# A change to a kernel

A Trainium2 kernel in raw Bass. Each change is traced through the code before it is run; then its result is given, and at the end why.

## The inputs

The reference program's inputs, by name, type and shape:

~~~text
x: float32 [2, 64, 64, 256]
L0_conv_Wq: float32 [256, 256]
L0_conv_Wk: float32 [256, 256]
L0_conv_Wv1: float32 [256, 256]
L0_conv_Wv2: float32 [256, 256]
L0_conv_Wo: float32 [256, 256]
L0_conv_ln_agg_g: float32 [256]
L0_conv_ln_agg_b: float32 [256]
L0_conv_W1: float32 [256, 512]
L0_conv_b1: float32 [512]
L0_conv_W2: float32 [512, 256]
L0_conv_b2: float32 [256]
L0_conv_ln_out_g: float32 [256]
L0_conv_ln_out_b: float32 [256]
L1_conv_mh_in_w: float32 [1160, 256]
L1_conv_mh_conv_w: float32 [640, 1, 4]
L1_conv_mh_conv_b: float32 [640]
L1_conv_mh_dt_bias: float32 [8]
L1_conv_mh_A_log: float32 [8]
L1_conv_mh_D: float32 [8]
L1_conv_mh_norm_w: float32 [512]
L1_conv_mh_out_w: float32 [256, 512]
L1_conv_mv_in_w: float32 [1160, 256]
L1_conv_mv_conv_w: float32 [640, 1, 4]
L1_conv_mv_conv_b: float32 [640]
L1_conv_mv_dt_bias: float32 [8]
L1_conv_mv_A_log: float32 [8]
L1_conv_mv_D: float32 [8]
L1_conv_mv_norm_w: float32 [512]
L1_conv_mv_out_w: float32 [256, 512]
L1_conv_fc_w: float32 [256, 1024]
L1_conv_fc_b: float32 [256]
~~~

## The kernel

This version passes the check below. Parts that the changes do not touch are left out, as marked.

~~~python
from contextlib import ExitStack
import concourse.bass as bass
from concourse import mybir
F32 = mybir.dt.float32
F32R = mybir.dt.float32r
ALU = mybir.AluOpType
ACT = mybir.ActivationFunctionType
AX_X = mybir.AxisListType.X
P = 128
BANK = 512
B, N, E = 2, 64, 256
H = 8
DK = E // H
PAIRS = H // 2
TOK = B * N * N
KT = E // P
F = 2 * E
FT = F // P
STRIPS = 4
STRIP_D = DK // STRIPS
SPLIT = (("hi", "hi"), ("lo", "hi"), ("hi", "lo"))
# ... lines 22 to 33 left out
CHUNK = 512
TT = CHUNK // P
SEQS = CHUNK // L
NCHUNK = TOK // CHUNK
A_LOG_MAX = 80.0
def need(eng, sem, value):
    if isinstance(value, int) and value <= 0:
        return
    eng.wait_ge(sem, value)
def need_apart(eng, passed, *waits):
    for sem, value in waits:
        need(eng, sem, value)
    eng.sem_inc(passed, 1)
class Tools:
    def __init__(self, nc, ctx, tag):
        self.nc, self.ctx, self.tag = nc, ctx, tag
    def sb(self, name, shape, dt=F32):
        return self.ctx.enter_context(self.nc.sbuf_tensor(f"{self.tag}_{name}", shape, dt))
    def banks(self, n=8):
        return [self.ctx.enter_context(self.nc.psum_tensor(f"{self.tag}_bank{i}", [P, BANK], F32)) for i in range(n)]
    def sem(self, name):
        return self.nc.alloc_semaphore(name=f"{self.tag}_{name}")
class Chain:
    def __init__(self, eng, sem, base=0):
        self.eng, self.sem, self.base, self.n = eng, sem, base, 0
# ... lines 59 to 65 left out
    def link(self, ins):
        self.mark(ins)
        self.wait()
# ... lines 69 to 73 left out
def block_attention(nc, x, W, qk_dram, v_dram, out_dram):
# ... lines 75 to 90 left out
    with ExitStack() as ctx:
        t_ = Tools(nc, ctx, "att")
        sb, sem = t_.sb, t_.sem
        bank = t_.banks(NB)
        X_ = [ctx.enter_context(nc.psum_tensor(f"att_x{u}", [P, BANK], F32)) for u in range(2)]
        v2ps = ctx.enter_context(nc.psum_tensor("att_v2ps", [P, 3 * BANK], F32))
# ... lines 97 to 105 left out
            wqk_ = {n: e_.sb(f"wqk_{n}", [P, 2, KT, E], F32R) for n in ("hi", "lo")}
            qk = [e_.sb(f"qk{u}", [P, 4, CHUNK]) for u in range(2)]
        att = [sb("att0", [P, B * N, N])]
# ... lines 109 to 114 left out
            wv_ = {n: e_.sb(f"wv_{n}", [P, KT, 2 * E], F32R) for n in ("hi", "lo")}
            xT = {n: [e_.sb(f"xT{u}_{n}", [P, KT, CHUNK], F32R) for u in range(2)] for n in ("hi", "lo")}
# ... lines 117 to 129 left out
        qk_w_loaded, v_w_loaded, w_split = sem("qk_w_loaded"), sem("v_w_loaded"), sem("w_split")
# ... lines 131 to 143 left out
        part = [v2ps[:, u * BANK:(u + 1) * BANK] for u in range(3)]
# ... lines 145 to 167 left out
        def _(sp):
# ... lines 169 to 177 left out
            def load_k(n, c):
                need(sp, scored, n * NG + (c - 1) * (KL // LB))
                for b in range(B):
                    for h2 in range(2):
                        lo = (2 * b + h2) * DK
# ... lines 183 to 189 left out
            def load_v1(c, half):
                for h2 in range(2):
                    sp.dma_start(v1[half][h2 * N:(h2 + 1) * N, :, :],
                                 v1_dram[c // 2, c % 2, h2][:, half * (N // 2):(half + 1) * (N // 2)])\
                        .then_inc(v1_loaded[half], 16)
            def store(c, e):
                pr, b = c // 2, c % 2
                sp.wait_ge(o_copied, c * N + (e + 1) * EB)
                rows = out_dram[pr * 2 * DK:(pr + 1) * 2 * DK, b * N * N + e * EB * N:b * N * N + (e + 1) * EB * N]
                for d8 in range(STRIP_D):
                    sp.dma_start(rows.rearrange("(x d) (i j) -> d x i j", d=STRIP_D, i=EB)[d8],
                                 ev[e % 2][d8:P:16, :, d8 * N:(d8 + 1) * N]).then_inc(o_stored[e % 2], 16)
# ... lines 202 to 260 left out
        PIECES = [(lo, min(lo + BANK // N, DD)) for lo in range(0, DD, BANK // N)]
# ... lines 262 to 273 left out
        def _(pool):
# ... lines 275 to 279 left out
            def norm(n, k):
                pool.wait_ge(inverted, n * NK + k + 1)
                v = raw[:, k * JK:(k + 1) * JK, :, :]
                pool.tensor_tensor(v, v, rinv[:, k * JK:(k + 1) * JK, :].unsqueeze(3).broadcast_to((P, JK, 2, N)),
                                   ALU.mult).then_inc(normed, 1)
            for t in range(XN):
                for e in range(2):
                    pool.wait_ge(qk_by[e], 2 * t + 2)
                pool.dma_start(qk_out[:, :, t * CHUNK:(t + 1) * CHUNK], qk[t % 2][:, :, :]).then_inc(qk_stored[t % 2], 16)
# ... lines 289 to 305 left out
        def _(dve):
# ... lines 307 to 311 left out
            def invert(n, k):
                js = slice(k * JK, (k + 1) * JK)
                dve.wait_ge(exped, n * NK + k + 1)
                if n == 0 or k >= SUMS_BY_ACT:
                    dve.tensor_reduce(rsum[:, js, :], raw[:, js, :, :], AX_X, ALU.add).then_inc(summed, 1)
# ... lines 317 to 322 left out
            def split_w(n):
                src, loaded, parts = ((wqk[:, :, :, :], qk_w_loaded, wqk_),
                                      (wv[:, :, :, :].rearrange("p k v n -> p k (v n)"), v_w_loaded, wv_))[n]
                hi, lo = (parts[h][:] for h in ("hi", "lo"))
                dve.wait_ge(loaded, 32)
                dve.tensor_copy(hi, src).then_inc(w_split, 1)
                dve.wait_ge(w_split, 2 * n + 1)
                dve.tensor_tensor(lo, src, hi, ALU.subtract).then_inc(w_split, 1)
            def xT_lo(u):
                if u < 2 * XN:
                    for k in range(KT):
                        dve.wait_ge(xT_hi_ready, 2 * u + k + 1)
                        dve.tensor_tensor(xT["lo"][u % 2][:, k, :], T_[u // XN][k], xT["hi"][u % 2][:, k, :],
                                          ALU.subtract).then_inc(xT_lo_ready, 1)
# ... lines 337 to 387 left out
        def _(pe):
# ... lines 389 to 417 left out
            def row(c, i):
# ... lines 419 to 453 left out
            def project_v(v, tile):
# ... lines 455 to 457 left out
                if v == 0:
                    pe.wait_ge(w_split, 4)
# ... lines 460 to 468 left out
            pe.wait_ge(w_split, 2)
# ... lines 470 to 484 left out
            for t in range(PAIRS * STEPS):
# ... lines 486 to 489 left out
                for i in (0, 1):
                    row(t // (N // 2), t % (N // 2) * 2 + i)
# ... lines 492 to 497 left out
        def _(act):
            act.wait_ge(w_zeroed, 2)
            def copy_scores(n, g):
# ... lines 501 to 503 left out
                act.activation(raw[:, :, :, g * LB:(g + 1) * LB],
                               X_[g % 2][:, :].rearrange("p (l h j) -> p j h l", l=LB, h=2), ACT.Copy, scale=-SCALE)\
                    .then_inc(s_copied, 1)
            def exps(n, j0, j1):
                for j in range(j0, j1):
                    if j % JK == 0:
                        act.wait_ge(least_found, n * NK + j // JK + 1)
                    for h in range(2):
                        a = raw[:, j, h, :]
                        if n == 0 or j >= SUMS_BY_ACT * JK:
                            ins = act.activation(a, a, ACT.Exp, scale=-1.0, bias=least[:, j, h:h + 1])
                        else:
                            ins = act.activation(a, a, ACT.Exp, scale=-1.0, bias=least[:, j, h:h + 1],
# ... lines 517 to 519 left out
            def copy_att(n, g):
# ... lines 521 to 524 left out
                act.activation(att[n % 2][:, :, g * JB:(g + 1) * JB],
                               X_[g % 2][:, :].rearrange("p (j m) -> p m j", j=JB), ACT.Copy).then_inc(t_copied, 1)
            def turn_v2_of_pool(c):
                act.wait_ge(v2_loaded, c * 32 + 32)
                need(act, av_by_pool, (c - 1) * (N // 2))
                act.activation(v2sb[c % 2][:, :, :], v2raw[:, DD:], ACT.Copy).then_inc(v2_in_sb, 1)
            def turn_v2(c, i):
# ... lines 532 to 537 left out
                lo, hi = PIECES[i]
                act.activation(v2d[:, lo:hi], v2raw[:, lo:hi], ACT.Copy).then_inc(v2_in_ps, 1)
            def build(c, k):
                half = k // 4
                if k % 4 == 0:
                    act.wait_ge(v1_loaded[half], c * 32 + 32)
                need(act, i_done, (c * 8 + k - 1) * WB)
                for h2 in range(2):
                    r = slice(h2 * N, (h2 + 1) * N)
                    act.activation(w[k % 2][r, :, :, h2 * 16:h2 * 16 + STRIP_D],
                                   v1[half][r, (k % 4) * WB:(k % 4 + 1) * WB, :]
                                   .rearrange("p i (s d) -> p i s d", s=STRIPS), ACT.Copy).then_inc(w_built, 1)
            def evict(c, i):
# ... lines 551 to 554 left out
                act.activation(ev[e % 2][:, i % EB, :], bank[(c * N + i) % NB][:, :], ACT.Copy).then_inc(o_copied, 1)
# ... lines 556 to 559 left out
            def xT_hi(u):
                if u < 2 * XN:
# ... lines 562 to 565 left out
                    for k in range(KT):
                        act.wait_ge(transposed, 2 * u + k + 1)
                        act.activation(xT["hi"][u % 2][:, k, :], T_[u // XN][k], ACT.Copy).then_inc(xT_hi_ready, 1)
            def evict_qk(t, m):
# ... lines 570 to 572 left out
                act.activation(qk[t % 2][:, m, :], Q_[(4 * t + m) % 6], ACT.Copy).then_inc(qk_by[0], 1)
            def evict_v(v, tile):
# ... lines 575 to 577 left out
                act.activation(vs[v % 2][:, tile, :], bank[(TT * v + tile) % NB][:, :], ACT.Copy).then_inc(v_by[0], 1)
# ... lines 579 to 622 left out
class Carried:
    def __init__(self, nc, ctx):
        t_ = Tools(nc, ctx, "dt")
        n = TOK // P
        self.win_hi = [t_.sb(f"win_hi{d}", [P, KT, DT0], F32R) for d in range(2)]
        self.win_lo = [t_.sb(f"win_lo{d}", [P, KT, DT0], F32R) for d in range(2)]
# ... lines 629 to 632 left out
def per_head(v, n):
    return v[:, :].unsqueeze(1).broadcast_to((P, n, NH))
def block_mlp(nc, x, attn_dram, W, x1, mamba, carried):
    with ExitStack() as ctx:
        t_ = Tools(nc, ctx, "mlp")
        sb, sem = t_.sb, t_.sem
        bank = t_.banks()
        WO_, HID_, OUT_ = bank[0:2], bank[2:6], bank[6:8]
        ORDER = (2, 3, 0, 1)
        HN = TOK // P // 2
        ident = sb("ident", [P, P])
        wo, w1, w2 = sb("wo", [P, KT, E]), sb("w1", [P, KT, F]), sb("w2", [P, FT, E])
        b1 = sb("b1", [P, FT])
        row = {n: sb(n, [P, E]) for n in ("g1", "be1", "b2", "g2", "be2")}
        eps = sb("eps", [P, 1])
        att = [sb(f"att{u}", [P, KT, CHUNK]) for u in range(2)]
# ... lines 649 to 656 stand in the diff
        std = [sb(f"std{n}", [P, TT]) for n in range(2)]
        rstd = [sb(f"rstd{n}", [P, TT]) for n in range(2)]
        wdt = sb("wdt", [P, KT, 32])
        x1T, raw_rows = sb("x1T", [P, KT, CHUNK]), sb("raw_rows", [P, P])
        win = sb("win", [P, KT, DT0])
        raw, dt, step_, dtb, nega = carried.raw, carried.dt, carried.step, carried.dtb, carried.nega
        ident_set, w_loaded, eps_set = sem("ident_set"), sem("w_loaded"), sem("eps_set")
        wo_loaded, rows_loaded = sem("wo_loaded"), sem("rows_loaded")
        in_loaded = [sem(f"in_loaded{u}") for u in range(2)]
# ... lines 666 to 672 stand in the diff
        o_stored = [sem(f"o_stored{u}") for u in range(2)]
        wdt_zeroed, wdt_loaded, win_loaded, win_split, dtw_loaded = (sem("wdt_zeroed"), sem("wdt_loaded"), sem("win_loaded"),
                                                                     sem("win_split"), sem("dtw_loaded"))
        x1_turned, x1T_copied, rows_done, rows_copied = (sem("x1_turned"), sem("x1T_copied"), sem("rows_done"),
                                                         sem("rows_copied"))
        raw_done, raw_copied = sem("raw_done"), sem("raw_copied")
# ... lines 679 to 688 stand in the diff
            def load(c, u):
# ... lines 690 to 695 stand in the diff
                sp.wait_ge(o_ready, c + 1)
                sp.dma_start(rows_out[c], o[u][:, :, :]).then_inc(o_stored[u], 16)
            def load_win(d):
                need(sp, win_split, 2 * KT * d)
                sp.dma_start(win[:, :, :], mamba[d]["in_wT"][:, 0:DT0].rearrange("(k p) n -> p k n", p=P))\
                    .then_inc(win_loaded, 16)
            sp.dma_start(wo[:, :, :], W["Wo"].rearrange("(k p) n -> p k n", p=P)).then_inc(wo_loaded, 16)
            load(0, 0)
            for n, name in (("g1", "ln_agg_g"), ("be1", "ln_agg_b"), ("b2", "b2"), ("g2", "ln_out_g"),
                            ("be2", "ln_out_b")):
                sp.dma_start(row[n][:, :], W[name].partition_broadcast(P)).then_inc(rows_loaded, 16)
            sp.dma_start(b1[:, :], W["b1"]).then_inc(rows_loaded, 16)
            load(1, 1)
            sp.dma_start(w1[:, :, :], W["W1"].rearrange("(k p) n -> p k n", p=P)).then_inc(w_loaded, 16)
            sp.dma_start(w2[:, :, :], W["W2"].rearrange("(k p) n -> p k n", p=P)).then_inc(w_loaded, 16)
            sp.wait_ge(wdt_zeroed, 1)
            for d in range(2):
                sp.dma_start(wdt[:, :, d * NH:(d + 1) * NH], mamba[d]["in_wT"][:, DT0:].rearrange("(k p) n -> p k n", p=P))\
                    .then_inc(wdt_loaded, 16)
                sp.dma_start(dtb[d][:, :], mamba[d]["dt_bias"].partition_broadcast(P)).then_inc(dtw_loaded, 16)
# ... lines 716 to 726 stand in the diff
        def _(pool):
# ... lines 728 to 753 stand in the diff
                if c >= NCHUNK:
                    return
                pe.wait_ge(h_ready, c + 1)
                for k in range(KT):
                    for t in range(TT):
                        mm = pe.transpose(WO_[k][:, t * P:(t + 1) * P], h[u][:, t, k * P:(k + 1) * P], ident[:, :])
                    mm.then_inc(h_turned, 1)
            def turn_x1(c):
                if c < 0:
                    return
                pe.wait_ge(o_ready, c + 1)
                pe.wait_ge(hid_ready, FT * min(c + 2, NCHUNK))
                need(pe, rows_copied, c)
                need(pe, raw_copied, 2 * c)
                for k in range(KT):
                    for t in range(TT):
                        mm = pe.transpose(HID_[k][:, t * P:(t + 1) * P], o[c % 2][:, t, k * P:(k + 1) * P], ident[:, :])
                    mm.then_inc(x1_turned, 1)
            def rows_of_dt(c):
# ... lines 773 to 777 left out
                for k in range(KT):
                    for t in range(TT):
                        mm = pe.matmul(HID_[0][t * 32:(t + 1) * 32, 0:P], wdt[:, k, :], x1T[:, k, t * P:(t + 1) * P],
                                       start=(k == 0), stop=(k == KT - 1))
                mm.then_inc(rows_done, 1)
            def turn_rows(c):
                if c < 0:
                    return
# ... lines 786 to 820 stand in the diff
                turn_x1(c - 2)
                mlp(c, c % 2)
            for c in (NCHUNK - 2, NCHUNK - 1):
                turn_x1(c)
                rows_of_dt(c)
                turn_rows(c)
# ... lines 827 to 840 stand in the diff
                need(act, rows_done, c)
                for k in range(KT):
                    act.wait_ge(x1_turned, 2 * c + k + 1)
                    act.activation(x1T[:, k, :], HID_[k][:, :], ACT.Copy).then_inc(x1T_copied, 1)
            def copy_rows(c):
                if c < 0:
# ... lines 847 to 849 left out
                act.activation(raw_rows[:, :], HID_[0][:, 0:P], ACT.Copy).then_inc(rows_copied, 1)
            def copy_raw(c):
# ... lines 852 to 854 left out
                for d in range(2):
                    act.activation(raw[d][:, c * TT:(c + 1) * TT, :],
                                   HID_[1][:, 0:P].rearrange("p (t h) -> p t h", t=TT)[:, :, d * NH:(d + 1) * NH],
                                   ACT.Copy).then_inc(raw_copied, 1)
            def relu(c, u):
# ... lines 860 to 865 stand in the diff
                    if i == 1:
# ... lines 867 to 875 stand in the diff
                    copy_hT(c + 1, 1 - c % 2)
                root(1, c)
                if c == 4:
                    act.wait_ge(nega_chain, 2)
                    for d in range(2):
# ... lines 881 to 890 left out
            for c in (NCHUNK - 2, NCHUNK - 1):
                copy_x1T(c)
                copy_rows(c)
                copy_raw(c)
            act.wait_ge(prod_ready, 1)
            act.activation(step_["u"][:, 0:HN, :], step_["u"][:, 0:HN, :], ACT.Exp)
# ... lines 897 to 904 stand in the diff
                chain.mark(ins)
                need_apart(dve, passed, (f_chain if n == 0 else b_chain, chain.value()))
                for t in range(TT):
                    ins = dve.bn_aggr(mv[n][:, t, :], stats[n][:, t, :])
                ins.then_inc(moments[n], 1)
                dve.wait_ge(moments[n], c + 1)
                dve.wait_ge(rooted[n], c + 1)
                chain.link(dve.reciprocal(rstd[n][:, :], std[n][:, :]))
                for t in range(TT):
# ... lines 914 to 925 stand in the diff
                    dve.tensor_tensor(h[u][:, s, :], WO_[half][:, :].rearrange("p (t e) -> p t e", t=2),
# ... lines 927 to 942 stand in the diff
                layer_norm(1, c, chain, hb[u], o[u], row["g2"], row["be2"], o_ready)
            def softplus(c):
                s = {n: v[:, 0:HN, :] for n, v in step_.items()}
                if c == 3:
                    dve.wait_ge(dtw_loaded, 64)
                    for d in range(2):
                        dve.tensor_scalar(nega[d][:, :], nega[d][:, :], A_LOG_MAX, None, ALU.min).then_inc(nega_chain, 1)
                if c == 6:
                    dve.wait_ge(nega_chain, 4)
                    for d in range(2):
                        dve.tensor_scalar(nega[d][:, :], nega[d][:, :], -1.0, None, ALU.mult).then_inc(nega_chain, 1)
                if c == 10:
                    dve.wait_ge(raw_copied, NCHUNK)
                    dve.tensor_tensor(s["x"], raw[0][:, 0:HN, :], per_head(dtb[0], HN), ALU.add).then_inc(dt_chain, 1)
                    dve.wait_ge(dt_chain, 1)
                    dve.scalar_tensor_tensor(out=s["e"], in0=s["x"], scalar=-1.0, in1=s["x"],
                                             op0=ALU.mult, op1=ALU.max).then_inc(x_ready, 1)
                if c == 12:
                    dve.wait_ge(e_ready, 1)
                    dve.tensor_scalar(s["u"], s["e"], 1.0, None, ALU.add).then_inc(dt_chain, 1)
                    dve.wait_ge(dt_chain, 2)
                    dve.scalar_tensor_tensor(out=s["d"], in0=s["u"], scalar=-1.0, in1=s["e"],
                                             op0=ALU.add, op1=ALU.subtract).then_inc(u_ready, 1)
                if c == 14:
                    dve.wait_ge(u_ready, 1)
                    dve.wait_ge(r_ready, 1)
                    dve.tensor_tensor(s["d"], s["d"], s["r"], ALU.mult).then_inc(dt_chain, 1)
                    dve.wait_ge(dt_chain, 3)
                    dve.tensor_tensor(s["lnu"], s["lnu"], s["d"], ALU.subtract).then_inc(dt_chain, 1)
                    dve.wait_ge(dt_chain, 4)
                    dve.scalar_tensor_tensor(out=dt[0][:, 0:HN, :], in0=s["x"], scalar=0.0, in1=s["lnu"],
                                             op0=ALU.max, op1=ALU.add).then_inc(dt_chain, 1)
                    dve.wait_ge(dt_chain, 5)
# ... lines 976 to 981 stand in the diff
                back(c, c % 2)
                softplus(c)
def block_mamba(nc, W2, x1, out, prev, carried, dt_dram):
    with ExitStack() as ctx:
        t_ = Tools(nc, ctx, "mb")
        sb, sem = t_.sb, t_.sem
# ... lines 988 to 995 left out
        ALL = 2 * NCHUNK
        DT_LINKS = 4
# ... lines 998 to 1001 left out
        win_hi, win_lo = carried.win_hi, carried.win_lo
        raw, dtt, step_of_dt, dtb, nega = carried.raw, carried.dt, carried.step, carried.dtb, carried.nega
        wf = [sb(f"wf{d}", [P, CT, E]) for d in range(2)]
        cw, cb = [[sb(f"{n}{d}", shape) for d in range(2)] for n, shape in (("cw", [P, GR, TAPS]), ("cb", [P, GR]))]
        dskip, normw = [[sb(f"{n}{d}", [P, CT]) for d in range(2)] for n in ("dskip", "normw")]
        bias = sb("bias", [P, E])
# ... lines 1008 to 1010 left out
        xT_hi, xT_lo = sb("xT_hi", [P, KT, CHUNK], F32R), sb("xT_lo", [P, KT, CHUNK], F32R)
        cv = sb("cv", [P, GR, CHUNK])
        xc = [sb(f"xc{u}", [P, CT, CHUNK]) for u in range(2)]
        zs = [sb(f"zs{u}", [P, CT, CHUNK]) for u in range(2)]
        bc = sb("bc", [DS, 2, CHUNK])
# ... lines 1016 to 1019 left out
        y = sb("y", [P, CT, CHUNK])
        ssr = sb("ssr", [P, CHUNK])
# ... lines 1022 to 1026 left out
        const_set, w_loaded, out_w_loaded = sem("const_set"), sem("w_loaded"), sem("out_w_loaded")
# ... lines 1028 to 1035 left out
        in_loaded = [sem(f"in_loaded{u}") for u in range(2)]
# ... lines 1037 to 1049 left out
        PARTS = [(0, HN, NT, -1), (1, 0, NT, 6)]
# ... lines 1051 to 1055 left out
        X_GROUP = [i for i, g in enumerate(GROUPS) if g[0] == "x"]
        Z_GROUP = [i for i, g in enumerate(GROUPS) if g[0] == "z"]
        XTOK_BANK = (1, 2, 0, 1)
        def way(c):
            return c // NCHUNK
        def io_value(c):
            n = c // 2 + 1
            rows_only = min(n, NCHUNK // 2)
# ... lines 1064 to 1069 left out
        def _(sp):
            def move(name, c, tile, to_dram, done):
# ... lines 1072 to 1075 left out
                for b in range(B):
                    for q in range(2):
                        a = tile[q * L:(q + 1) * L, 2 * b:2 * b + 2, :]
                        d = grid[name][b, q, :, c - NCHUNK]
                        sp.dma_start(*((d, a) if to_dram else (a, d))).then_inc(done, 16)
            def load_x1(c):
                if c < ALL:
                    need(sp, turned, 2 * (c - 1))
                    move("x", c, xin[c % 2], False, in_loaded[c % 2])
            def load_prev(c):
                if NCHUNK <= c < ALL:
                    if c == NCHUNK:
                        for u in range(2):
                            sp.wait_ge(o_stored[u], NCHUNK // 2 * 16)
                    sp.wait_ge(out_read, TT * (c - 1))
                    move("p", c, pv[c % 2], False, pv_loaded[c % 2])
            def load_decay(c):
                if c < ALL:
                    need(sp, scanned, PAIR * c)
                    for q in range(2):
                        src = dt_dram[way(c)].rearrange("(g q n) -> g q n", g=4, q=2)[c % NCHUNK // 4, q]
# ... lines 1097 to 1105 left out
            for d, w in enumerate(W2):
                sp.dma_start(cw[d][:], w["conv_w"]).then_inc(w_loaded, 16)
                sp.dma_start(cb[d][:], w["conv_b"]).then_inc(w_loaded, 16)
            for d, w in enumerate(W2):
# ... lines 1110 to 1113 left out
                if d == 0:
                    load_x1(1)
                    sp.dma_start(bias[:, :], w["fc_b"].partition_broadcast(P)).then_inc(out_w_loaded, 16)
# ... lines 1117 to 1123 left out
            for k in range(ALL + 1):
# ... lines 1125 to 1130 left out
                for n, (d, n0, n1, first) in enumerate(PARTS):
# ... lines 1132 to 1145 left out
        def _(pool):
# ... lines 1147 to 1158 left out
            def inject(c):
                if c in (NCHUNK // 2, NCHUNK):
                    pool.wait_ge(dt_ready, c // (NCHUNK // 2))
                for p in range(PAIR):
                    pool.tensor_tensor(inj[:, p], diag[:, :].unsqueeze(1).broadcast_to((P, NH, L)),
# ... lines 1164 to 1178 left out
        def _(pe):
# ... lines 1180 to 1194 left out
            def turn_decay(n, b):
                _, n0, n1, _ = PARTS[n]
# ... lines 1197 to 1201 left out
            def turn_x1(c):
                pe.wait_ge(in_loaded[c % 2], io_value(c))
# ... lines 1204 to 1323 left out
        def _(act):
            def copy_x1(c):
                need(act, proj_done, NG * c)
                for k in range(KT):
                    act.wait_ge(turned, 2 * c + k + 1)
                    act.activation(xT_hi[:, k, :], PR_[(2, 0)[k]][:, :], ACT.Copy).then_inc(xT_copied, 1)
# ... lines 1330 to 1340 left out
            def silu_bc(c):
                act.wait_ge(conv_done, GR * c + 1)
                need(act, g_done, c)
                for n in range(2):
                    r = slice(n * DS, (n + 1) * DS)
                    act.activation(bc[:, n, :], cv[r, CT, :], ACT.Silu, bias=cb[way(c)][r, CT:CT + 1]).then_inc(bc_silued, 1)
            def silu_x(c, m):
                need(act, y_read, 4 * (c - 1))
                act.wait_ge(conv_done, GR * c + m + 2)
                act.activation(xc[c % 2][:, m, :], cv[:, m, :], ACT.Silu, bias=cb[way(c)][:, m:m + 1]).then_inc(x_silued, 1)
            def copy_xtok(c):
                need(act, y_done, 4 * c)
                for p in range(PAIR):
                    act.wait_ge(xtok_done, PAIR * c + p + 1)
                    act.activation(xtok[:, p, :], PR_[XTOK_BANK[p]][:, :], ACT.Copy).then_inc(xtok_copied, 1)
            def square(c, half):
                act.wait_ge(gated, 2 * c + half + 1)
                s = slice(2 * half, 2 * half + 2)
                act.activation(zs[c % 2][:, s, :], y[:, s, :], ACT.Square).then_inc(squared, 1)
            def copy_sums(c):
                act.wait_ge(ss_done, c + 1)
                need(act, col_done, c)
                act.activation(ssr[:, :], PR_[1][:, :], ACT.Copy).then_inc(ss_copied, 1)
            def exp_negative(n):
                _, n0, n1, _ = PARTS[n]
# ... lines 1366 to 1368 left out
            def log_and_inverse(n):
                _, n0, n1, _ = PARTS[n]
# ... lines 1371 to 1375 left out
            def decay_of(n):
                _, n0, n1, _ = PARTS[n]
                act.wait_ge(prod_ready, n + 1)
                act.activation(step_of_dt["u"][:, n0:n1, :], step_of_dt["u"][:, n0:n1, :], ACT.Exp).then_inc(dA_ready, 1)
            def copy_dAT(n, b):
                _, n0, n1, _ = PARTS[n]
# ... lines 1382 to 1390 left out
            act.wait_ge(w_loaded, 16 * 4)
# ... lines 1392 to 1426 left out
        def _(dve):
# ... lines 1428 to 1431 left out
            def scale_by_norm(d):
                dve.wait_ge(folded, d + 1)
                for m in range(CT):
                    dve.tensor_scalar(wf[d][:, m, :], (YA_, YB_)[d][m // 2][:, (m % 2) * E:(m % 2 + 1) * E],
                                      normw[d][:, m:m + 1], None, ALU.mult).then_inc(wf_ready, 1)
# ... lines 1437 to 1439 left out
            def parts_of(n):
                d, n0, n1, _ = PARTS[n]
                return d, n1 - n0, {name: t[:, n0:n1, :] for name, t in step_of_dt.items()}, slice(n0, n1)
            def dt_of_raw(n):
                d, count, s, r = parts_of(n)
                chain = Chain(dve, dt_chain, DT_LINKS * n)
# ... lines 1446 to 1448 left out
                dve.scalar_tensor_tensor(out=s["e"], in0=s["x"], scalar=-1.0, in1=s["x"],
                                         op0=ALU.mult, op1=ALU.max).then_inc(x_ready, 1)
            def one_plus(n):
                d, count, s, r = parts_of(n)
                chain = Chain(dve, dt_chain, DT_LINKS * n + 1)
                dve.wait_ge(e_ready, n + 1)
                chain.link(dve.tensor_scalar(s["u"], s["e"], 1.0, None, ALU.add))
                dve.scalar_tensor_tensor(out=s["d"], in0=s["u"], scalar=-1.0, in1=s["e"],
                                         op0=ALU.add, op1=ALU.subtract).then_inc(u_ready, 1)
            def softplus(n):
                d, count, s, r = parts_of(n)
                chain = Chain(dve, dt_chain, DT_LINKS * n + 2)
# ... lines 1461 to 1464 left out
                dve.scalar_tensor_tensor(out=dtt[d][:, r, :], in0=s["x"], scalar=0.0, in1=s["lnu"],
                                         op0=ALU.max, op1=ALU.add).then_inc(dt_ready, 1)
# ... lines 1467 to 1490 left out
            def scan(c, p):
# ... lines 1492 to 1495 left out
                dve.tensor_tensor_scan(S[:, p, :], dAb[:, p, :], inj[:, p].rearrange("p h t -> p (h t)"),
                                       0.0, ALU.mult, ALU.add).then_inc(scanned, 1)
# ... lines 1498 to 1504 left out
            def add_skip(c, half):
# ... lines 1506 to 1508 left out
                for q in range(2):
                    dve.wait_ge(y_done, 4 * c + 2 * half + q + 1)
                    for hp in range(2):
                        m = 2 * half + hp
                        pq = "p (a q t) -> p q a t"
                        ins = dve.scalar_tensor_tensor(
# ... lines 1515 to 1519 left out
            def gate(c, half):
                dve.wait_ge(y_read, 4 * c + 2 * half + 2)
                dve.wait_ge(z_silued, CT * c + 2 * half + 2)
                s = slice(2 * half, 2 * half + 2)
                dve.tensor_tensor(y[:, s, :], y[:, s, :], zs[c % 2][:, s, :], ALU.mult).then_inc(gated, 1)
            def mean_square(c):
                dve.wait_ge(col_done, c + 1)
                dve.tensor_scalar(ms[:, :], PR_[1][:, 0:TT], 1.0 / DI, EPS, ALU.mult, ALU.add).then_inc(col_read, 1)
            def scale_out(c, t):
                if t == 0:
                    if way(c):
                        dve.wait_ge(pv_loaded[c % 2], 64 * ((c - NCHUNK) // 2 + 1))
# ... lines 1532 to 1535 left out
                dve.scalar_tensor_tensor(out=ot[c % 2][:, t, :], in0=YA_[t // 2][:, (t % 2) * E:(t % 2 + 1) * E],
                                         scalar=rstd[:, t:t + 1], in1=pv[c % 2][:, t, :] if way(c) else bias[:, :],
                                         op0=ALU.mult, op1=ALU.add).then_inc(out_read, 1)
# ... lines 1539 to 1598 left out
def build(nc, T, out):
    def scratch(name, shape):
        return nc.dram_tensor(name, shape, F32, kind="Internal").ap()
# ... lines 1602 to 1613 left out
    with ExitStack() as ctx:
        carried = Carried(nc, ctx)
# ... lines 1616 to 1649 left out
~~~

## The check

Each version is built for the chip and then run in the instruction-level simulator with its race detector on. The run must end, and the outputs must be finite and agree with the reference within bounds. A version can fail by a data race, a semaphore race, a deadlock, NaN or inf, wrong values, a read of memory that it has not written, or a refusal by the build. The simulator fills memory that was never written with NaN and refuses most reads of bytes that still belong to an earlier tile. The race detector takes semaphore waits and drains, with what follows from them, as order. Queue order serves between TensorE's matmuls and transposes, except in the row-tile case below; on another engine it does not order a compute instruction's write after an earlier compute instruction's read, whatever the distance. It also counts as data races, when nothing orders them, two engines on one PSUM bank and 32-partition quadrant, reads included; two matmuls from different row tiles of one tiling mode into one bank and quadrant; and two Pool instructions in which different Q7 cores both read or both write the same 16 partitions, the cores being counted from each operand's start partition. A wait on an engine's compute instruction covers its earlier compute instructions. Most reads of SBUF or PSUM bytes last written under another tensor's name are refused, padding included.

## Change 1, to the kernel above

~~~diff
--- before.py
+++ after.py
@@ -649,8 +649,12 @@
         xin = [sb(f"xin{u}", [P, TT, E]) for u in range(2)]
         h = [sb(f"h{u}", [P, TT, E]) for u in range(2)]
         hb = [sb(f"hb{u}", [P, TT, E]) for u in range(2)]
-        hT = [sb(f"hT{u}", [P, KT, CHUNK]) for u in range(2)]
+        hT = {n: [sb(f"hT{u}_{n}", [P, KT, CHUNK], F32R) for u in range(2)] for n in ("hi", "lo")}
+        wo_, w1_, w2_ = [{n: sb(f"{w}_{n}", shape, F32R) for n in ("hi", "lo")}
+                         for w, shape in (("wo", [P, KT, E]), ("w1", [P, KT, F]), ("w2", [P, FT, E]))]
+        att_ = {n: sb(f"att_{n}", [P, KT, CHUNK], F32R) for n in ("hi", "lo")}
         hid = sb("hid", [P, FT, CHUNK])
+        hid_ = {n: sb(f"hid_{n}", [P, FT, CHUNK], F32R) for n in ("hi", "lo")}
         o = [sb(f"o{u}", [P, TT, E]) for u in range(2)]
         stats = [sb(f"stats{n}", [P, TT, 6]) for n in range(2)]
         mv = [sb(f"mv{n}", [P, TT, 2]) for n in range(2)]
@@ -666,7 +670,9 @@
         wo_done, added = sem("wo_done"), sem("added")
         moments, rooted = [sem(f"moments{n}") for n in range(2)], [sem(f"rooted{n}") for n in range(2)]
         f_chain, b_chain = sem("f_chain"), sem("b_chain")
-        h_ready, h_turned, hT_ready = sem("h_ready"), sem("h_turned"), sem("hT_ready")
+        h_ready, h_turned, hT_hi_ready, hT_lo_ready = sem("h_ready"), sem("h_turned"), sem("hT_hi_ready"), sem("hT_lo_ready")
+        w_split, att_hi_ready, att_lo_ready = sem("w_split"), sem("att_hi_ready"), sem("att_lo_ready")
+        hid_hi_ready, hid_lo_ready, o_gained = sem("hid_hi_ready"), sem("hid_lo_ready"), sem("o_gained")
         hid_done, hid_ready, w2_done, w2_added = sem("hid_done"), sem("hid_ready"), sem("w2_done"), sem("w2_added")
         o_ready, b2_added = sem("o_ready"), sem("b2_added")
         passed = sem("passed")
@@ -679,10 +685,12 @@
         nega_chain, dt_chain, x_ready, e_ready, u_ready = (sem("nega_chain"), sem("dt_chain"), sem("x_ready"),
                                                            sem("e_ready"), sem("u_ready"))
         ln_ready, r_ready, prod_ready = sem("ln_ready"), sem("r_ready"), sem("prod_ready")
-        LINKS = (4, 4)
+        LINKS = (4, 3)
         rows_in = x.rearrange("(c t p) e -> c p t e", t=TT, p=P)
         rows_out = x1.rearrange("(c t p) e -> c p t e", t=TT, p=P)
         attv = attn_dram.rearrange("(k p) t -> p k t", p=P)
+        def wide(v):
+            return v[:, :].unsqueeze(1).broadcast_to((P, TT, E))
         block = ctx.enter_context(nc.Block())
         @block.sync
         def _(sp):
@@ -690,6 +698,7 @@
                 if c >= NCHUNK:
                     return
                 need(sp, added, 2 * c - 2)
+                need(sp, att_lo_ready, c - 1)
                 sp.dma_start(att[u][:, :, :], attv[:, :, c * CHUNK:(c + 1) * CHUNK]).then_inc(in_loaded[u], 16)
                 sp.dma_start(xin[u][:, :, :], rows_in[c]).then_inc(in_loaded[u], 16)
             def store(c, u):
@@ -716,11 +725,13 @@
                 sp.dma_start(nega[d][:, :], mamba[d]["A_log"].partition_broadcast(P)).then_inc(dtw_loaded, 16)
             for c in range(NCHUNK):
                 load(c + 2, c % 2)
-                store(c, c % 2)
+                if c > 0:
+                    store(c - 1, (c - 1) % 2)
                 if c == 2:
                     load_win(0)
-                if c == 5:
+                if c == 8:
                     load_win(1)
+            store(NCHUNK - 1, (NCHUNK - 1) % 2)
             for u in range(2):
                 sp.wait_ge(o_stored[u], NCHUNK // 2 * 16)
         @block.gpsimd
@@ -728,26 +739,70 @@
             pool.memset(eps[:, :], EPS).then_inc(eps_set, 1)
             make_identity(pool, ident, ident_set)
             pool.memset(wdt[:, :, :], 0.0).then_inc(wdt_zeroed, 1)
-            for d in range(2):
+            def split_weights(n, w, parts):
+                pool.tensor_copy(parts["hi"][:, :, :], w[:, :, :]).then_inc(w_split, 1)
+                pool.wait_ge(w_split, 2 * n + 1)
+                pool.tensor_tensor(parts["lo"][:, :, :], w[:, :, :], parts["hi"][:, :, :], ALU.subtract).then_inc(w_split, 1)
+            def att_lo(c):
+                if c < NCHUNK:
+                    pool.wait_ge(att_hi_ready, c + 1)
+                    need(pool, wo_done, 2 * c)
+                    pool.tensor_tensor(att_["lo"][:, :, :], att[c % 2][:, :, :], att_["hi"][:, :, :], ALU.subtract)\
+                        .then_inc(att_lo_ready, 1)
+            def hid_lo(c):
+                need(pool, w2_done, 2 * c)
+                for i, m in enumerate(ORDER):
+                    pool.wait_ge(hid_ready, FT * c + i + 1)
+                    pool.tensor_tensor(hid_["lo"][:, m, :], hid[:, m, :], hid_["hi"][:, m, :], ALU.subtract)\
+                        .then_inc(hid_lo_ready, 1)
+            def add_be2(c):
+                pool.wait_ge(o_gained, c + 1)
+                pool.tensor_tensor(o[c % 2][:, :, :], o[c % 2][:, :, :], wide(row["be2"]), ALU.add).then_inc(o_ready, 1)
+            def add_b2(c):
+                if c < NCHUNK:
+                    pool.wait_ge(h_ready, c + 1)
+                    need(pool, o_gained, c - 1)
+                    pool.tensor_tensor(hb[c % 2][:, :, :], h[c % 2][:, :, :], wide(row["b2"]), ALU.add).then_inc(b2_added, 1)
+            def win_hi(d):
                 pool.wait_ge(win_loaded, 16 * d + 16)
                 for k in range(KT):
                     pool.tensor_copy(carried.win_hi[d][:, k], win[:, k]).then_inc(win_split, 1)
+            def win_lo(d, k):
                 pool.wait_ge(win_split, 2 * KT * d + KT)
-                for k in range(KT):
-                    pool.tensor_tensor(carried.win_lo[d][:, k], win[:, k], carried.win_hi[d][:, k], ALU.subtract)\
-                        .then_inc(win_split, 1)
-                pool.wait_ge(win_split, 2 * KT * d + 2 * KT)
+                pool.tensor_tensor(carried.win_lo[d][:, k], win[:, k], carried.win_hi[d][:, k], ALU.subtract)\
+                    .then_inc(win_split, 1)
+            pool.wait_ge(wo_loaded, 16)
+            split_weights(0, wo, wo_)
+            att_lo(0)
+            pool.wait_ge(w_loaded, 32)
+            split_weights(1, w1, w1_)
+            att_lo(1)
+            split_weights(2, w2, w2_)
+            pool.wait_ge(rows_loaded, 16 * 6)
+            add_b2(0)
+            for c in range(NCHUNK):
+                att_lo(c + 2)
+                hid_lo(c)
+                if c > 0:
+                    add_be2(c - 1)
+                add_b2(c + 1)
+                for d in range(2):
+                    if c == 4 + 6 * d:
+                        win_hi(d)
+                    if c in (5 + 6 * d, 6 + 6 * d):
+                        win_lo(d, c - 5 - 6 * d)
+            add_be2(NCHUNK - 1)
         @block.tensor
         def _(pe):
             pe.wait_ge(ident_set, 2)
-            pe.wait_ge(wo_loaded, 16)
+            pe.wait_ge(w_split, 2)
             def times_wo(c, u):
-                pe.wait_ge(in_loaded[u], (c // 2) * 32 + 32)
-                need(pe, hT_ready, 2 * c)
+                pe.wait_ge(att_lo_ready, c + 1)
+                need(pe, hT_lo_ready, 2 * c)
                 for t in range(TT):
-                    for k in range(KT):
-                        mm = pe.matmul(WO_[t // 2][:, (t % 2) * E:(t % 2 + 1) * E], att[u][:, k, t * P:(t + 1) * P],
-                                       wo[:, k, :], start=(k == 0), stop=(k == KT - 1))
+                    for n, (k, xn, wn) in enumerate([(k, xn, wn) for k in range(KT) for xn, wn in SPLIT]):
+                        mm = pe.matmul(WO_[t // 2][:, (t % 2) * E:(t % 2 + 1) * E], att_[xn][:, k, t * P:(t + 1) * P],
+                                       wo_[wn][:, k, :], start=(n == 0), stop=(n == 3 * KT - 1))
                     if t % 2:
                         mm.then_inc(wo_done, 1)
             def turn_h(c, u):
@@ -786,35 +841,43 @@
                 pe.wait_ge(rows_copied, c + 1)
                 pe.transpose(HID_[1][:, 0:P], raw_rows[:, :], ident[:, :]).then_inc(raw_done, 1)
             def mlp(c, u):
-                pe.wait_ge(hT_ready, 2 * c + 2)
+                pe.wait_ge(hT_lo_ready, 2 * c + 2)
                 for i, m in enumerate(ORDER):
                     need(pe, hid_ready, FT * (c - 1) + i + 1)
                     if c >= 2 and m == 0:
                         pe.wait_ge(rows_copied, c - 1)
                     if c >= 2 and m == 1:
                         pe.wait_ge(raw_copied, 2 * (c - 1))
-                    for k in range(KT):
-                        mm = pe.matmul(HID_[m][:, :], w1[:, k, m * P:(m + 1) * P], hT[u][:, k, :],
-                                       start=(k == 0), stop=(k == KT - 1))
+                    for n, (k, xn, wn) in enumerate([(k, xn, wn) for k in range(KT) for xn, wn in SPLIT]):
+                        mm = pe.matmul(HID_[m][:, :], w1_[wn][:, k, m * P:(m + 1) * P], hT[xn][u][:, k, :],
+                                       start=(n == 0), stop=(n == 3 * KT - 1))
                     mm.then_inc(hid_done, 1)
                     if i == 0:
                         rows_of_dt(c - 2)
                     if i == 1:
                         turn_rows(c - 2)
                 need(pe, w2_added, 2 * c)
-                for t in range(TT):
-                    for i, k in enumerate(ORDER):
-                        if t == 0:
-                            pe.wait_ge(hid_ready, FT * c + i + 1)
-                        mm = pe.matmul(OUT_[t // 2][:, (t % 2) * E:(t % 2 + 1) * E], hid[:, k, t * P:(t + 1) * P],
-                                       w2[:, k, :], start=(i == 0), stop=(i == FT - 1))
-                    if t % 2:
-                        mm.then_inc(w2_done, 1)
-                    if t == 2:
-                        turn_h(c + 1, 1 - u)
+                times_w2(c, 0, "hi")
+                times_w2(c, 2, "hi")
+                times_w2(c, 0, "lo")
+                times_w2(c, 1, "hi")
+                times_w2(c, 1, "lo").then_inc(w2_done, 1)
+                times_w2(c, 2, "lo")
+                turn_h(c + 1, 1 - u)
+                times_w2(c, 3, "hi")
+                times_w2(c, 3, "lo").then_inc(w2_done, 1)
+            def times_w2(c, t, part):
+                for i, k in enumerate(ORDER):
+                    if t == 0:
+                        pe.wait_ge(hid_hi_ready if part == "hi" else hid_lo_ready, FT * c + i + 1)
+                    for wn in ("hi", "lo") if part == "hi" else ("hi",):
+                        mm = pe.matmul(OUT_[t // 2][:, (t % 2) * E:(t % 2 + 1) * E], hid_[part][:, k, t * P:(t + 1) * P],
+                                       w2_[wn][:, k, :], start=(part == "hi" and i == 0 and wn == "hi"),
+                                       stop=(part == "lo" and i == FT - 1))
+                return mm
             times_wo(0, 0)
             turn_h(0, 0)
-            pe.wait_ge(w_loaded, 32)
+            pe.wait_ge(w_split, 6)
             for c in range(NCHUNK):
                 if c + 1 < NCHUNK:
                     times_wo(c + 1, 1 - c % 2)
@@ -827,14 +890,18 @@
         @block.scalar
         def _(act):
             act.wait_ge(eps_set, 1)
-            act.wait_ge(rows_loaded, 16 * 6)
+            def att_hi(c):
+                if c < NCHUNK:
+                    act.wait_ge(in_loaded[c % 2], (c // 2) * 32 + 32)
+                    need(act, wo_done, 2 * c)
+                    act.activation(att_["hi"][:, :, :], att[c % 2][:, :, :], ACT.Copy).then_inc(att_hi_ready, 1)
             def root(n, c):
                 act.wait_ge(moments[n], c + 1)
                 act.activation(std[n][:, :], mv[n][:, :, 1], ACT.Sqrt, bias=eps[:, :]).then_inc(rooted[n], 1)
             def copy_hT(c, u):
                 for k in range(KT):
                     act.wait_ge(h_turned, 2 * c + k + 1)
-                    act.activation(hT[u][:, k, :], WO_[k][:, :], ACT.Copy).then_inc(hT_ready, 1)
+                    act.activation(hT["hi"][u][:, k, :], WO_[k][:, :], ACT.Copy).then_inc(hT_hi_ready, 1)
             def copy_x1T(c):
                 if c < 0:
                     return
@@ -860,6 +927,7 @@
                 need(act, w2_done, 2 * c)
                 for i, m in enumerate(ORDER):
                     act.wait_ge(hid_done, FT * c + i + 1)
+                    act.activation(hid_["hi"][:, m, :], HID_[m][:, :], ACT.Relu, bias=b1[:, m:m + 1]).then_inc(hid_hi_ready, 1)
                     act.activation(hid[:, m, :], HID_[m][:, :], ACT.Relu, bias=b1[:, m:m + 1]).then_inc(hid_ready, 1)
                     if i == 0:
                         copy_rows(c - 2)
@@ -867,9 +935,13 @@
                         copy_raw(c - 2)
                         if c + 1 < NCHUNK:
                             root(0, c + 1)
+            att_hi(0)
+            att_hi(1)
+            act.wait_ge(rows_loaded, 16 * 6)
             root(0, 0)
             copy_hT(0, 0)
             for c in range(NCHUNK):
+                att_hi(c + 2)
                 copy_x1T(c - 2)
                 relu(c, c % 2)
                 if c + 1 < NCHUNK:
@@ -897,8 +969,6 @@
         @block.vector
         def _(dve):
             dve.wait_ge(rows_loaded, 16 * 6)
-            def wide(v):
-                return v[:, :].unsqueeze(1).broadcast_to((P, TT, E))
             def layer_norm(n, c, chain, v, out, gain, bias, done):
                 for t in range(TT):
                     ins = dve.bn_stats(stats[n][:, t, :], v[:, t, :])
@@ -914,12 +984,17 @@
                     ins = dve.tensor_scalar(out[:, t, :], v[:, t, :], mv[n][:, t, 0:1], rstd[n][:, t:t + 1],
                                             ALU.subtract, ALU.mult)
                 chain.link(ins)
-                chain.link(dve.tensor_tensor(out[:, :, :], out[:, :, :], wide(gain), ALU.mult))
+                gained = dve.tensor_tensor(out[:, :, :], out[:, :, :], wide(gain), ALU.mult)
+                if n == 1:
+                    gained.then_inc(o_gained, 1)
+                    return
+                chain.link(gained)
                 dve.tensor_tensor(out[:, :, :], out[:, :, :], wide(bias), ALU.add).then_inc(done, 1)
             def front(c, u):
                 chain = Chain(dve, f_chain, c * LINKS[0])
                 dve.wait_ge(in_loaded[u], (c // 2) * 32 + 32)
                 need(dve, h_turned, 2 * c - 2)
+                need(dve, b2_added, c - 1)
                 for half in range(2):
                     dve.wait_ge(wo_done, 2 * c + half + 1)
                     s = slice(2 * half, 2 * half + 2)
@@ -927,16 +1002,22 @@
                                       xin[u][:, s, :], ALU.add).then_inc(added, 1)
                 dve.wait_ge(added, 2 * c + 2)
                 layer_norm(0, c, chain, h[u], h[u], row["g1"], row["be1"], h_ready)
-                dve.wait_ge(h_ready, c + 1)
+            def low_of_hT(c, u):
+                if c < NCHUNK:
+                    for k in range(KT):
+                        dve.wait_ge(hT_hi_ready, 2 * c + k + 1)
+                        dve.tensor_tensor(hT["lo"][u][:, k, :], WO_[k][:, :], hT["hi"][u][:, k, :], ALU.subtract)\
+                            .then_inc(hT_lo_ready, 1)
             def back(c, u):
                 chain = Chain(dve, b_chain, c * LINKS[1])
-                dve.tensor_tensor(hb[u][:, :, :], h[u][:, :, :], wide(row["b2"]), ALU.add).then_inc(b2_added, 1)
                 dve.wait_ge(b2_added, c + 1)
                 for half in range(2):
                     dve.wait_ge(w2_done, 2 * c + half + 1)
                     s = slice(2 * half, 2 * half + 2)
                     dve.tensor_tensor(hb[u][:, s, :], OUT_[half][:, :].rearrange("p (t e) -> p t e", t=2),
                                       hb[u][:, s, :], ALU.add).then_inc(w2_added, 1)
+                    if half == 0:
+                        low_of_hT(c + 1, 1 - u)
                 dve.wait_ge(w2_added, 2 * c + 2)
                 need(dve, o_stored[u], (c // 2) * 16)
                 need(dve, x1_turned, 2 * (c - 1))
@@ -976,6 +1057,7 @@
                     dve.wait_ge(nega_chain, 6)
                     dve.tensor_tensor(s["u"], dt[0][:, 0:HN, :], per_head(nega[0], HN), ALU.mult).then_inc(prod_ready, 1)
             front(0, 0)
+            low_of_hT(0, 0)
             for c in range(NCHUNK):
                 if c + 1 < NCHUNK:
                     front(c + 1, 1 - c % 2)
~~~

### Trace

1. Hunks in order.
- 649: `hT` becomes F32R hi/lo pairs. New `wo_`, `w1_`, `w2_`, `att_` (single slot) and `hid_` (single slot).
- 666: semaphores hT_hi/lo_ready, w_split, att_hi/lo_ready, hid_hi/lo_ready, o_gained.
- 679: LINKS becomes (4, 3), and `wide` moves up.
- SP: `load` also waits on att_lo_ready. Stores lag one chunk, and load_win(1) moves to c == 8.
- Pool: weight splits, att_lo, hid_lo, add_be2, add_b2, win_hi and win_lo spread over the loop.
- PE: three-term products, with `times_w2` reordered across OUT_ banks.
- ACT: att_hi, a second Relu, and rows_loaded moved later.
- DVE: low_of_hT, gain without bias for n == 1, b2 add removed, h_ready wait removed.

2. Space. In bytes per partition: ident 512, weights 10240, rows about 5136, att 8192, xin+h+hb 24576, hT 16384, split weights 20480, att_ 8192, hid+hid_ 24576, o 8192, x1T+raw_rows+wdt 4864. That is about 131,300. `win` depends on DT0, which is left out. With DI = 512 and a 128-wide B/C group it is 1152, so 9216 for win and 36,864 for the four carried splits. With NH = 8, raw, dt and six steps take about 20,500. The total is near 198,000 against about 212,992, some 15 KB spare. It rests on inferred shapes, but nothing printed exceeds the room.

3. Is `att_` overwritten too early? NCHUNK = 16. `att_hi(c)` waits `need(act, wo_done, 2 * c)`, so chunk c-1's products are complete, and these waited `att_lo_ready` c, which covers Pool's read of hi. For c = 1 the wait is 2; for c = 2 it is 4; for c = 15 it is 30. att_lo waits the same value. `load(c)` waits att_lo_ready c-1, meaning chunk c-2 was consumed, and Pool's subtract follows ACT's read of the same `att` slot. xin is protected by `added` 2c-2. Both in_loaded waiters of the slot have passed before the reload, so its count is not mixed.

4. Start-up cycle? Pool splits wo (w_split 2) and att_lo(0) waits att_hi(0). PE passes w_split 2 and runs times_wo(0), giving wo_done 2. ACT then runs att_hi(1), and Pool, after splitting w1, runs att_lo(1). DVE front(0) gets root(0,0) from ACT, which has passed rows_loaded. h_ready 1 lets PE turn_h(0) proceed, copy_hT(0) gives hT_hi_ready 2, and low_of_hT(0) gives hT_lo_ready 2. w_split reaches 6 with the w2 split, ahead of add_b2(0). No cycle shows. Within a split, the lo subtract waits `2 * n + 1`, so its read of hi is ordered.

5. Middle trip, c = 5. ACT att_hi(7) needs load(7) and wo_done 14. SP issues load(7) in its loop 5, after store(3) in loop 4. PE times_wo(6) needs att_lo_ready 7 (Pool loop 4) and hT_lo_ready 12 (DVE back(4)). turn_x1(3) needs o_ready 4, which is add_be2(3) in Pool loop 4, after hid_lo(4). hid_lo(4) depends on relu(4), whose matmuls precede on PE. DVE front(6) needs b2_added 5, which is add_b2(4) in Pool loop 3. back(5) needs b2_added 6 (Pool loop 4), x1_turned 8 (turn_x1(3), ahead of mlp(5)), and o_stored for chunk 3 (SP loop 4). All are earlier in their queues.

6. Can back(5) stall on low_of_hT(6) between halves? It waits hT_hi_ready 13 and 14. copy_hT(6) follows relu(5) on ACT and needs h_turned 14. PE issues turn_h(6) right after the first w2_done and the t = 2 lo products, and its h_ready 7 came from front(6), already done. relu(5)'s root(0,6) needs only front(6)'s moments. The second w2_done comes after turn_h and needs nothing from back's second half. No circular wait.

7. WO_ banks. ACT reads bank k, then increments hT_hi_ready; DVE waits `2 * c + k + 1` before reading the same bank, so the two readers never overlap on it. times_wo(c) waits hT_lo_ready 2c, after both readers. turn_h waits h_ready, after DVE's residual reads of WO_.

8. The hT slot. copy_hT(c+1) overwrites the slot of c-1. Its h_turned wait covers PE's mlp(c-1) matmuls and, through PE's earlier hT_lo_ready wait, DVE's read of hi. low_of_hT inherits this through hT_hi_ready. Ordered.

9. `hid` and `hid_`. relu(c) waits w2_done 2c. The last chunk-(c-1) product is `times_w2(c, 3, "lo")`, after PE passed hid_lo_ready for all four pieces, so Pool's reads of hid and hid_hi are finished. Pool waits hid_ready, issued on ACT after the hi write, so both are visible. HID_ reuse waits hid_ready, the later of ACT's two reads.

10. Accumulation in OUT_. The Trainium skill's PSUM page says a first_mm matmul clears the bits of the whole bank. Does t = 1's start hurt t = 0? The t = 0 lo group ends before `times_w2(c, 1, "hi")` begins. In OUT_[1], t = 2 hi and lo both end before t = 3 hi starts. t = 0 and t = 2 open together sit in different banks. Start is set only at hi, i == 0, wn == "hi". All four column blocks receive hi·hi, hi·lo and lo·hi. The first w2_done follows t = 1 lo and covers OUT_[0]; the second follows t = 3 lo and covers OUT_[1].

11. Layer norm count: mark of bn_stats, link of reciprocal, link of tensor_scalar make 3 for n == 1, matching LINKS[1] = 3; n == 0 adds the gain link, 4. Pool's bias add waits `o_gained`. o's reuse waits o_stored and x1_turned, both after o_ready.

12. hb and h. add_b2(c) waits h_ready c+1 and o_gained c-1, so DVE has finished with the hb slot of c-2. front(c) waits h_turned 2c-2 and b2_added c-1, so PE and Pool have finished with that h slot. The removed h_ready wait served only DVE's old read of h in back, now gone.

13. win. load_win(0) at SP c = 2, win_hi(0) at Pool c = 4, win_lo at 5 and 6, making win_split 4. load_win(1) at SP c = 8 waits 4. win_hi(1) at c = 10, lo at 11 and 12. The dropped final Pool wait is covered: the last store waits o_ready 16, a later Pool instruction.

14. Engine rules. Pool operands are all SBUF. low_of_hT has one PSUM input. Pool operands all start at partition 0. Pool with F32R outputs and mixed subtract inputs is already used by the win split. The tail (add_be2(15), store(15), turn_x1(15)) waits o_ready 16, which is produced.

15. No fault is found. The riskiest new access is DVE's second read of WO_ beside ACT, with PE's reuse of those banks; `dve.wait_ge(hT_hi_ready, 2 * c + k + 1)` and `need(pe, hT_lo_ready, 2 * c)` close it. What remains uncertain is the partly inferred space total and the omitted lines. The forecast is that it passes.

Verdict before the run: it passes the check (chance of passing: 84 in 100).

### Result

The version passed the check. It also gave the right result on a Trainium2 chip.

## Why change 1 passed

A near version deadlocked:

~~~text
DeadlockException: Deadlock detected!
simulate(): machine quiescent with 47 timeline(s) still parked — deadlock:
  core 0 I-11150: parked on SemWait { wait: SyncWait { sync_type: semaphore, id: 129, ant_name: Some("mlp_o_ready"), wait_mode: sem_ge_imm, wait_value: Some(1), wait_reg: None }, receive_overhead_ns: 0 }
  core 0 I-11280: parked on SemWait { wait: SyncWait { sync_type: semaphore, id: 120, ant_name: Some("mlp_att_hi_ready"), wait_mode: sem_ge_imm, wait_value: Some(4), wait_reg: None }, receive_overhead_ns: 8 }
[cut]
~~~

From that version to this one:

~~~diff
--- before.py
+++ after.py
@@ -726,9 +726,11 @@
             for c in range(NCHUNK):
                 load(c + 2, c % 2)
-                store(c, c % 2)
+                if c > 0:
+                    store(c - 1, (c - 1) % 2)
                 if c == 2:
                     load_win(0)
                 if c == 8:
                     load_win(1)
+            store(NCHUNK - 1, (NCHUNK - 1) % 2)
             for u in range(2):
                 sp.wait_ge(o_stored[u], NCHUNK // 2 * 16)
~~~

The riskiest place is SP's queue order. `add_be2(c - 1)`, which raises `o_ready`, now runs on Pool in loop c, behind `att_lo(c + 2)`. That waits for `att_hi_ready` c + 3, and ACT's `att_hi(c + 2)` waits for the DMA of `load(c + 2)`.

The near version had `store(c, c % 2)` directly after `load(c + 2, c % 2)`. In loop 0, SP issues `load(2)`, then parks in `store(0)` on `o_ready` 1. That increment is `add_be2(0)` in Pool loop 1, behind `att_lo(3)`, which waits for `att_hi_ready` 4. `att_hi(3)` needs `load(3)`, which stands in SP loop 1 behind the parked store. The message shows both waits: I-11150 on `mlp_o_ready` 1 (likely SP) and I-11280 on `mlp_att_hi_ready` 4 (likely Pool).

With `store(c - 1, (c - 1) % 2)`, SP loop 1 issues `load(3)` before it waits for `o_ready` 1, so the circle is open. In every loop the load that Pool needs now precedes the store.

The kernel before the change also had `store(c, c % 2)`. There DVE's layer norm raised `o_ready`, with no wait on `load(c + 3)`. The rule, that a queue stops at an unmet wait, comes from the code and the message. This version also ran correctly on a chip.

The trace in hindsight. Step 5 decided it: "SP issues load(7) in its loop 5, after store(3) in loop 4", with `add_be2(3)` in Pool loop 4. It followed the lagged store at a middle trip but did not draw the circle that the old order closes, and step 4 stopped before the first store.

Step 9 is false in one index: "The last chunk-(c-1) product is `times_w2(c, 3, "lo")`"; it is `times_w2(c - 1, 3, "lo")`. Step 14 lists `add_be2(15)` among the waiters on `o_ready` 16; it waits for `o_gained` 16 and raises `o_ready` to 16.

Step 15 ranked the `WO_` banks riskiest, where the near run points to SP's store. Step 2's total rested on the left-out DT0 and NH; the build settles that the space suffices. Step 11 counted links through a partly left-out `Chain`; the pass supports its 4 and 3.

To carry over. When the increment that a DMA queue waits on moves to another engine, list what that engine must finish first. Check that each load it needs stands ahead of that wait in the DMA queue, starting from the first trip.
